# A change to a kernel

A Trainium2 kernel in Tile. Each change is traced through the code before it is run; then its result is given, and at the end why.

## The inputs

The reference program's inputs, by name, type and shape:

~~~text
x: float32 [8, 512, 256]
ctx_768: float32 [8, 512, 192]
g_xattn: float32 [1]
g_ffn: float32 [1]
L0_xattn_Wq: float32 [256, 256]
L0_xattn_bq: float32 [256]
L0_xattn_Wk: float32 [192, 256]
L0_xattn_bk: float32 [256]
L0_xattn_Wv: float32 [192, 256]
L0_xattn_bv: float32 [256]
L0_xattn_Wo: float32 [256, 256]
L0_xattn_bo: float32 [256]
L0_ffn_gate_weight: float32 [8, 256]
L0_ffn_w1: float32 [8, 1024, 256]
L0_ffn_b1: float32 [8, 1024]
L0_ffn_w2: float32 [8, 256, 1024]
L0_ffn_b2: float32 [8, 256]
~~~

## The kernel

This version passes the check below. Parts that the changes do not touch are left out, as marked.

~~~python
from contextlib import ExitStack
import numpy as np
import concourse.bass as bass
import concourse.tile as tile
from concourse import mybir
from concourse._compat import with_exitstack
from concourse.masks import make_identity
F32 = mybir.dt.float32
F32R = mybir.dt.float32r
I32 = mybir.dt.int32
AF = mybir.ActivationFunctionType
ALU = mybir.AluOpType
AX = mybir.AxisListType
PSUM = bass.MemoryType.PSUM
DRAM = bass.MemoryType.DRAM
B, S, D, CK = 8, 512, 256, 192
NH, DH = 16, 16
E, H = 8, 1024
P = 128
NT = B * S
NTT = NT // P
KTH = 4 * 256 * 6
SCALE = DH ** -0.5
CLAMP = 10000.0
NG = 2
CAP = 1792
def f32(ap):
    return ap.bitcast(F32)
@with_exitstack
def gated_block(ctx, tc, x, ctxT, gx, gf, Wq, bq, Wk, bk, Wv, bv, Wo, bo, gwT, w1T, b1T, w2T, b2, tri, before, total, inside, out):
    nc = tc.nc
    pe, act, dve, pool, sp = nc.tensor, nc.scalar, nc.vector, nc.gpsimd, nc.sync
    ar = ctx.enter_context(tc.tile_pool(name="ar", bufs=1))
    drp = ctx.enter_context(tc.tile_pool(name="drp", bufs=1, space=DRAM))
    dr2 = ctx.enter_context(tc.tile_pool(name="dr2", bufs=2, space=DRAM))
    ps_s = ctx.enter_context(tc.tile_pool(name="ps_s", bufs=3, space=PSUM))
    ps_x = ctx.enter_context(tc.tile_pool(name="ps_x", bufs=4, space=PSUM))
    ps_o = ctx.enter_context(tc.tile_pool(name="ps_o", bufs=1, space=PSUM))
    def ctile(shape, dt, name):
        return ar.tile(shape, dt, name=name, tag=name)
    NB = 3
    qs = [ctile([P, 8, S], F32R, f"qs{i}") for i in range(NB)]
    ks = [ctile([P, 4, S], F32R, f"ks{i}") for i in range(NB)]
    vs = [ctile([P, 4, NH, 32], F32, f"vs{i}") for i in range(2)]
    mxall = ctile([P, 2 * B, 32], F32, "mxall")
    ident = ctile([P, P], F32, "ident")
    make_identity(nc, ident)
    ones = ctile([P, P], F32, "ones")
    pool.memset(ones, 1.0)
    logits = ctile([P, NTT, E], F32, "logits")
# ... lines 51 to 56 stand in the diff
    xld = drp.tile([P, 2, NT], F32, name="xld")
    def split_w(raw, shape, name):
        hi, lo = ctile(shape, F32R, name + "h"), ctile(shape, F32R, name + "l")
        dve.tensor_copy(hi, raw)
        dve.tensor_tensor(lo, raw, f32(hi), ALU.subtract)
        return hi, lo
    def load_w(src, name):
        raw = ar.tile([P, 2, D], F32, name=name + "r", tag="wraw", bufs=2)
        act.dma_start(raw, src.rearrange("(c p) n -> p c n", p=P))
        return split_w(raw, [P, 2, D], name)
    def load_kv(src, name):
        raw = ar.tile([P, 2, D], F32, name=name + "r", tag="wraw", bufs=2)
        act.dma_start(raw[:, 0, :], src[0:P])
        act.dma_start(raw[0:64, 1, :], src[P:CK])
        act.dma_start(raw[64:P, 1, :], src[P:CK])
        hi, lo = split_w(raw, [P, 2, D], name)
        dve.memset(f32(lo)[64:P, 1, :], 0.0)
        return hi, lo
    def layernorm(src, name, eng=None):
        st = ar.tile([P, 4, 6], F32, name="st" + name, tag="st", bufs=2)
        mv = ar.tile([P, 4, 2], F32, name="mv" + name, tag="mv", bufs=2)
        for t in range(4):
            dve.bn_stats(st[:, t, :], src[:, t, :])
        for t in range(4):
            dve.bn_aggr(mv[:, t, :], st[:, t, :])
        v = ar.tile([P, 4], F32, name="v" + name, tag="v", bufs=2)
        r = ar.tile([P, 4], F32, name="r" + name, tag="r", bufs=2)
        u = ar.tile([P, 4], F32, name="u" + name, tag="u", bufs=2)
        nm = ar.tile([P, 4], F32, name="nm" + name, tag="nm", bufs=2)
        dve.tensor_scalar(v, mv[:, :, 1], 1e-5, None, ALU.add)
        sh = ar.tile([P, 4], I32, name="sh" + name, tag="sh", bufs=2)
        dve.tensor_scalar(sh, v.bitcast(I32), 1, None, ALU.logical_shift_right)
# ... lines 89 to 96 stand in the diff
        eng.tensor_scalar(nm, nm, -1.0, None, ALU.mult)
        xn = ar.tile([P, 4, D], F32, name="xn" + name, tag="xn")
        for t in range(4):
            act.activation(xn[:, t, :], src[:, t, :], AF.Identity, bias=nm[:, t : t + 1], scale=r[:, t : t + 1])
        return xn
    def transposed(xn, name, pst=ps_x, ptag="x"):
        hi = ar.tile([P, 2, S], F32R, name="h" + name, tag="xth")
        lo = ar.tile([P, 2, S], F32R, name="l" + name, tag="xtl")
        for c in range(2):
            pt = pst.tile([P, S], F32, name=f"pt{name}{c}", tag=ptag)
            for t in range(4):
                pe.transpose(pt[:, t * P : (t + 1) * P], xn[:, t, c * P : (c + 1) * P], ident)
            act.copy(hi[:, c, :], pt)
            dve.tensor_tensor(lo[:, c, :], pt, f32(hi[:, c, :]), ALU.subtract)
            yield
        return hi, lo
    FS, TS = 4, 1
    def iter_load(b):
        for _ in range(4):
            yield
        load(b)
    xbs, qds, kds, ods, raws, x2s = {}, {}, {}, {}, {}, {}
    def load(b):
        xb = xbs[b] = ar.tile([P, 4, D], F32, name=f"x{b}", tag="x", bufs=4)
        sp.dma_start(xb, x[b].rearrange("(t p) d -> p t d", p=P))
        c0 = ar.tile([P, S], F32, name=f"c0{b}", tag="c0")
        c1 = ar.tile([P, S], F32, name=f"c1{b}", tag="c1")
        sp.dma_start(c0, ctxT[b, 0:P])
        sp.dma_start(c1[0:64], ctxT[b, P:CK])
        sp.dma_start(c1[64:P], ctxT[b, P:CK])
        raws[b] = c0, c1
    def front(b):
        xb = xbs[b]
        c0, c1 = raws[b]
        c0h = ar.tile([P, S], F32R, name=f"c0h{b}", tag="c0h")
        c0l = ar.tile([P, S], F32R, name=f"c0l{b}", tag="c0l")
        c1x = ar.tile([P, S], F32R, name=f"c1x{b}", tag="c1x")
        xn = layernorm(xb, f"a{b}")
        pool.tensor_copy(c0h, c0)
        pool.tensor_tensor(c0l, c0, f32(c0h), ALU.subtract)
        pool.tensor_copy(c1x, c1)
        pool.tensor_tensor(c1x[64:P], c1[64:P], f32(c1x[64:P]), ALU.subtract)
        yield
        yield
        xth, xtl = yield from transposed(xn, f"xt{b}")
        qd = qds[b] = dr2.tile([2, 4, 2, 3, 16, S], F32, name=f"qd{b}", tag="qd")
        kd = kds[b] = dr2.tile([2, 4, 2, 3, 16, S], F32, name=f"kd{b}", tag="kd")
        for m in range(2):
# ... lines 145 to 147 left out
            for terms, bias, d, pieces, nm in ((kt, bks, kd, (0, 0, 1), "k"), (qt, bqs, qd, (0, 1, 0), "q")):
# ... lines 149 to 151 left out
                hl = ar.tile([P, 2, S], F32R, name=f"{nm}hl{b}{m}", tag=nm + "hl")
# ... lines 153 to 157 left out
        for _ in range(FS):
            yield
        vt = vs[b % 2]
        for t2 in range(2):
            pv = ps_x.tile([P, 2, D], F32, name=f"pv{b}{t2}", tag="x")
            for tt in range(2):
                ts_ = slice((2 * t2 + tt) * P, (2 * t2 + tt + 1) * P)
# ... lines 165 to 184 left out
    def maxima(g):
# ... lines 186 to 192 left out
        if hd == 7:
            pt = ps_x.tile([32, P], F32, name=f"pmt{h}", tag="x")
            pe.transpose(pt, mx, ident)
            mh = ar.tile([32, P], F32R, name=f"mh{h}", tag="mh")
            ml = ar.tile([32, P], F32R, name=f"ml{h}", tag="ml")
# ... lines 198 to 206 left out
    prs, pos, last = {}, {}, {}
    def scores(g):
        h, par, kt = g // 8, g // 4 % 2, g % 4
        q, k = qs[h % NB], ks[h % NB]
        pr = prs[g] = ar.tile([P, 4, S], F32, name=f"pr{g}", tag="pr", bufs=3)
        for i in range(4):
            pss = ps_s.tile([P, S], F32, name=f"pss{g}_{i}", tag="s")
# ... lines 214 to 234 left out
    def tail(b):
        pst, ptag = (ps_s, "s") if b == B - 1 else (ps_x, "x")
        xb, od = xbs[b], ods[b]
        eng = dve if b == B - 1 else pool
        sm = ar.tile([P, 64], F32, name=f"sm{b}", tag="sm", bufs=2)
# ... lines 240 to 243 left out
        oc = ar.tile([P, 2, S], F32, name=f"oc{b}", tag="oc")
        rc = ar.tile([P, 2, S], F32, name=f"rc{b}", tag="rc")
        for c in range(2):
            sp.dma_start(oc[:, c, :], od[c, :, :, 0:16, :].rearrange("i par d n -> (i par) d n"))
        for c in range(2):
            last["rc"] = sp.dma_start(rc[:, c, :], rd[c].rearrange("m (o n) -> m o n", o=1).broadcast_to([8, 16, S]))
# ... lines 250 to 252 left out
        for t in range(4):
            eng.tensor_tensor(xb[:, t, :], xb[:, t, :], tgbo, ALU.add)
        oh = ar.tile([P, 2, S], F32R, name=f"oh{b}", tag="oh")
        for c in range(2):
            eng.tensor_tensor(oc[:, c, :], oc[:, c, :], rc[:, c, :], ALU.mult)
            act.copy(oh[:, c, :], oc[:, c, :])
        ol = ar.tile([P, 2, S], F32R, name=f"ol{b}", tag="rc")
        for c in range(2):
            eng.tensor_tensor(ol[:, c, :], oc[:, c, :], f32(oh[:, c, :]), ALU.subtract)
        yield
        yield
        for t2 in range(2):
            pp = pst.tile([P, 2, D], F32, name=f"pp{b}{t2}", tag=ptag)
            for tt in range(2):
                ts_ = slice((2 * t2 + tt) * P, (2 * t2 + tt + 1) * P)
                terms = [(l[:, c, ts_], w[:, c, :]) for c in range(2) for l, w in ((oh, woh), (oh, wol), (ol, woh))]
                for i, (l, w) in enumerate(terms):
                    pe.matmul(pp[:, tt, :], l, w, start=i == 0, stop=i == len(terms) - 1)
            dve.scalar_tensor_tensor(
                xb[:, 2 * t2 : 2 * t2 + 2, :], pp, tg[:, 0:1], xb[:, 2 * t2 : 2 * t2 + 2, :], ALU.mult, ALU.add
            )
            yield
        if b < B // 2:
            sp.dma_start(x1d[b * S : (b + 1) * S].rearrange("(t p) d -> p t d", p=P), xb)
        xn2 = layernorm(xb, f"f{b}", eng)
        sp.dma_start(xn2d[b * S : (b + 1) * S].rearrange("(t p) d -> p t d", p=P), xn2)
        yield
        yield
        yield
        x2h, x2l = yield from transposed(xn2, f"x2{b}", pst, ptag)
        sp.dma_start(xhd[:, :, b * S : (b + 1) * S], f32(x2h))
        sp.dma_start(xld[:, :, b * S : (b + 1) * S], f32(x2l))
        x2s[b] = x2h, x2l
        yield
        pg = pst.tile([P, 4, E], F32, name=f"pg{b}", tag=ptag)
        for t in range(4):
            ts_ = slice(t * P, (t + 1) * P)
            terms = [(l[:, c, ts_], w[:, c, :]) for c in range(2) for l, w in ((x2h, gwh), (x2h, gwl), (x2l, gwh))]
            for i, (l, w) in enumerate(terms):
                pe.matmul(pg[:, t, :], l, w, start=i == 0, stop=i == len(terms) - 1)
        dve.tensor_copy(logits[:, 4 * b : 4 * b + 4, :], pg)
# ... lines 294 to 300 stand in the diff
        w2 = w2s[e] = ar.tile([P, 8, S], F32R, name=f"w2{e}", tag=f"qs{o}").rearrange("p (a b) (c d) -> p a (b c) d", a=2, d=D)
        b2s[e] = ar.tile([P, D], F32, name=f"b2{e}", tag="b2", bufs=2)
        sp.dma_start(b2s[e], b2[e : e + 1].broadcast_to([P, D]))
        for i in range(4):
            c, hs = i // 2, slice(i % 2 * 512, i % 2 * 512 + 512)
            raw = ar.tile([P, 2, D], F32, name=f"r1{e}{i}", tag="wraw", bufs=2).rearrange("p a d -> p (a d)")
# ... lines 307 to 312 stand in the diff
            raw = ar.tile([P, 2, D], F32, name=f"r2{e}{i}", tag="wraw", bufs=2)
# ... lines 314 to 319 stand in the diff
    def ffn(e, name, xh, xl, store, early=False):
        w1h, w1l, w2 = w1hs[e], w1ls[e], w2s[e]
        yps, ytag = (ps_x, "x") if e == 0 else (ps_s, "s")
        ys = [yps.tile([P, 2, D], F32, name=f"y{name}{i}", tag=ytag) for i in range(2)]
        for hc in range(8):
            hs = slice(hc * P, (hc + 1) * P)
            ph = ps_x.tile([P, S], F32, name=f"ph{name}{hc}", tag="x")
            terms = [(w[:, c, hs], xt[:, c, :]) for c in range(2) for w, xt in ((w1h, xh), (w1l, xh), (w1h, xl))]
            for i, (w, xt) in enumerate(terms):
                pe.matmul(ph, w, xt, start=i == 0, stop=i == len(terms) - 1)
            k = hcount[0] % 3
            hcount[0] += 1
            hf = ar.tile([P, S], F32, name=f"hf{name}{hc}", tag=HF[k])
            hh = ar.tile([P, S], F32R, name=f"hh{name}{hc}", tag=HH[k])
            hl = ar.tile([P, S], F32R, name=f"hl{name}{hc}", tag=HL[k])
# ... lines 335 to 341 stand in the diff
                for i, (h, a) in enumerate(((hh, 0), (hh, 1), (hl, 0))):
                    pe.matmul(y, h[:, tts], w2[:, a, hc, :], start=hc == 0 and i == 0 and tt % 2 == 0, stop=hc == 7 and i == 2 and tt % 2 == 1)
            yield
        ysb = ar.tile([P, 4, D], F32, name=f"ysb{name}", tag=("qhl", "khl")[ycount[0] % 2])
        ycount[0] += 1
        for i in range(2):
            part = ysb[:, 2 * i : 2 * i + 2, :]
            b2x = b2s[e].rearrange("p (o d) -> p o d", o=1).broadcast_to([P, 2, D])
            if early:
                act.copy(part, ys[i])
                pool.tensor_tensor(part, part, b2x, ALU.add)
            else:
                dve.tensor_tensor(part, ys[i], b2x, ALU.add)
        store(ysb)
    ycount = [0]
    dve.memset(f32(qs[0])[0:100], 0.0)
    dve.memset(f32(ks[0])[96:100], 1.0)
    load(0)
    sp.dma_start(b1s, b1T)
    sp.dma_start(graw[:, 0:1], gx.rearrange("(o e) -> o e", o=1).broadcast_to([P, 1]))
    sp.dma_start(graw[:, 1:2], gf.rearrange("(o e) -> o e", o=1).broadcast_to([P, 1]))
    act.activation(tg, graw, AF.Tanh)
    wkh, wkl = load_kv(Wk, "wk")
    wqh, wql = load_w(Wq, "wq")
    bqs, bks = ctile([P, 2], F32, "bqs"), ctile([P, 2], F32, "bks")
    act.dma_start(bqs, bq.rearrange("(c p) -> p c", p=P))
    act.dma_start(bks, bk.rearrange("(c p) -> p c", p=P))
    bvb, tgbo = ctile([P, D], F32, "bvb"), ctile([P, D], F32, "tgbo")
    wvh, wvl = load_kv(Wv, "wv")
    f0 = front(0)
    for _ in range(8):
        next(f0)
    pool.dma_start(bvb, bv.rearrange("(o d) -> o d", o=1).broadcast_to([P, D]))
    pool.dma_start(tgbo, bo.rearrange("(o d) -> o d", o=1).broadcast_to([P, D]))
# ... lines 376 to 381 left out
    for _ in f0:
        pass
    woh, wol = load_w(Wo, "wo")
    graw_w = ctile([P, 2, E], F32, "gwr")
    act.dma_start(graw_w, gwT.rearrange("(c p) e -> p c e", p=P))
    gwh, gwl = split_w(graw_w, [P, 2, E], "gw")
    pool.tensor_scalar(tgbo, tgbo, tg[:, 0:1], None, ALU.mult)
# ... lines 389 to 391 left out
    NR = 16 * B
    fronts = {16 * b - 24 - FS: b for b in range(1, B)}
    tails = {16 * b + 16 + TS: b for b in range(B)}
    running = []
    for g in range(-LEAD - FS, NR + 40):
        if g in fronts:
            b = fronts[g]
            running.append(front(b))
            if b + 1 < B:
                running.append(iter_load(b + 1))
        if g in tails:
            running.append(tail(tails[g]))
        if 0 <= g + LEAD < NR:
            maxima(g + LEAD)
        if 0 <= g < NR:
            scores(g)
        if 1 <= g < NR + 1:
            values(g - 1)
        if g >= 0 and g % 8 == 0 and g // 8 + 2 < 2 * B:
            stack(g // 8 + 2)
        if g == NR - 15:
            running.append(load_expert(0))
        for it in list(running):
            if next(it, 1) == 1:
                running.remove(it)
    assert not running
    lflat = logits.rearrange("p t e -> p (t e)")
    gates = ar.tile([P, D], F32, name="gates", tag="tgbo").rearrange("p (t e) -> p t e", e=E)
    kp = ar.tile([P, 2, D], F32, name="kp", tag="wql")
# ... lines 421 to 427 stand in the diff
    before_s = ar.tile([P, 2, D], F32, name="before", tag="wqh")
    for dst, src in ((tri_s, tri), (before_s, before), (total_s, total), (inside_s, inside)):
        sp.dma_start(dst, src)
    cmp_ = gates.rearrange("p t e -> p (t e)")
    def below(name, n):
        for j in range(n):
            dve.tensor_scalar(cmp_, lflat, f[:, j : j + 1].bitcast(F32), 0.0, ALU.is_lt, ALU.add, accum_out=cnt[:, j : j + 1])
# ... lines 435 to 458 stand in the diff
    tot = ctile([P, 2], F32, "tot")
    dve.tensor_copy(tot, pn)
    pr_ = ps_s.tile([P, NTT * E + NG * E], F32, name="prank", tag="s")
    rank, npg = pr_[:, 0 : NTT * E], pr_[:, NTT * E :]
    totb = [tot[:, i : i + 1].broadcast_to([P, P]) for i in range(2)]
    pe.matmul(rank, tri_s, kflat, start=True, stop=False)
    pe.matmul(rank, totb[0], before_s[:, 0, :], start=False, stop=False)
    pe.matmul(rank, totb[1], before_s[:, 1, :], start=False, stop=True)
    pe.matmul(npg, totb[0], total_s[:, 0, :], start=True, stop=False)
    pe.matmul(npg, totb[1], total_s[:, 1, :], start=False, stop=True)
    nk = ctile([P, NG * E], F32, "nk")
    dve.tensor_copy(nk, npg)
    place = ctile([P, NTT, E], I32, "place")
    fetch = ctile([P, NTT, E], I32, "fetch")
    v4 = "p (a g e) -> p a g e"
    dve.tensor_tensor(
        pa.rearrange(v4, g=NG, e=E),
        inside_s.rearrange("p (a g o) -> p a g o", g=NG, o=1).broadcast_to([P, NTT // NG, NG, E]),
        nk.rearrange("p (o g e) -> p o g e", o=1, g=NG).broadcast_to([P, NTT // NG, NG, E]),
        ALU.add,
    )
    dve.tensor_tensor(pa, pa, rank, ALU.subtract)
    dve.tensor_tensor(pb, rank, pa, ALU.subtract)
    dve.tensor_tensor(pb, pb, kflat, ALU.mult)
    dve.tensor_tensor(place.rearrange("p t e -> p (t e)"), pa, pb, ALU.add)
# ... lines 484 to 491 stand in the diff
        with tc.issue_after(last["rc"].ins):
            sp.dma_start(rows[i], xn2d[i * 2 * S : (i + 1) * 2 * S].rearrange("(u t p) d -> p u t d", p=P, u=2))
    accl = ar.tile([P, 8, S], F32, name="accl", tag="qs0").rearrange("p a (b d) -> p (a b) d", d=D)
    with tc.issue_after(last["rc"].ins):
        sp.dma_start(accl, x1d.rearrange("(t p) d -> p t d", p=P))
    def acc(t):
        return accl[:, t, :] if t < NTT // 2 else xbs[t // 4][:, t % 4, :]
    xcd = {(e, g): drp.tile([NT // NG, D], F32, name=f"xc{e}{g}") for e in range(1, E) for g in range(NG)}
    ycd = {(e, g): drp.tile([CAP, D], F32, name=f"yc{e}{g}") for e in range(1, E) for g in range(NG)}
# ... lines 501 to 514 stand in the diff
            sp.dma_start(yg, y0d[t2 * 2 * P : (t2 + 1) * 2 * P].rearrange("(t p) d -> p t d", p=P))
# ... lines 516 to 532 stand in the diff
        for g in range(NG):
            blocks += [(g, k + i) for i in range(min(4, NBK - k))]
    NTL = len(blocks) // 4
    def runs(j):
        r = []
        for i, (g, k) in enumerate(blocks[4 * j : 4 * j + 4]):
            if r and r[-1][0] == g:
                r[-1][2] += 1
            else:
                r.append([g, k, 1, i])
        return r
    def dview(t, k, n):
        return t[k * P : (k + n) * P].rearrange("(t p) d -> p t d", p=P)
    xcount = [0]
    def prepare(e, j):
        n = xcount[0] % 2
        xcount[0] += 1
        xc = ar.tile([P, 4, D], F32, name=f"xg{e}{j}", tag=("xn", "oc")[n])
        for g, k, m, i in runs(j):
            sp.dma_start(xc[:, i : i + m, :], dview(xcd[e, g], k, m))
        hi = ar.tile([P, 2, S], F32R, name=f"xgh{e}{j}", tag=("oh", "xth")[n])
        lo = ar.tile([P, 2, S], F32R, name=f"xgl{e}{j}", tag=("rc", "xtl")[n])
        for c in range(2):
            pt = ps_o.tile([P, S], F32, name=f"ptg{e}{j}{c}", tag="o")
            for t in range(4):
                pe.transpose(pt[:, t * P : (t + 1) * P], xc[:, t, c * P : (c + 1) * P], ident)
# ... lines 559 to 564 stand in the diff
    xq = ar.tile([P, 8, S], F32R, name="xq", tag="qs2").rearrange("p (i h c) n -> p i h c n", i=2, h=2)
    wload = None
    NE = 6
    for u in range(B):
        us = slice(u * S, (u + 1) * S)
        if u < 6:
            xh, xl = xq[:, u % 2, 0], xq[:, u % 2, 1]
        elif u == 6:
            xh = ar.tile([P, 2, S], F32R, name="x6h", tag="oh")
            xl = ar.tile([P, 2, S], F32R, name="x6l", tag="rc")
        else:
            xh, xl = x2s[u]
        if u < 7:
            sp.dma_start(f32(xh), xhd[:, :, us])
            sp.dma_start(f32(xl), xld[:, :, us])
        if u == 6:
            wload = load_expert(1)
        for hc, _ in enumerate(ffn(0, f"0_{u}_", xh, xl, lambda ysb: sp.dma_start(dview(y0d, 4 * u, 4), ysb), u < NE)):
            if wload and next(wload, 1) == 1:
                wload = None
            if u == B - 1 and hc == 3:
                nxt = prepare(1, 0)
    for e in range(1, E):
        todo = []
        if e == 1:
            todo += [(gather, 0, t2) for t2 in range(NTT // 2)]
        if e + 2 < E:
            todo += [(scatter, e + 2, t) for t in range(NTT)]
        wload = load_expert(e + 1) if e + 1 < E else None
        gdone = 0
        for j in range(NTL):
            xh, xl = nxt
            def store(ysb):
                for g, k, m, i in runs(j):
                    sp.dma_start(dview(ycd[e, g], k, m), ysb[:, i : i + m, :])
            for hc, _ in enumerate(ffn(e, f"{e}_{j}_", xh, xl, store)):
                if hc == 3 and (j + 1 < NTL or e + 1 < E):
# ... lines 602 to 618 stand in the diff
    a = {k: np.asarray(v) for k, v in inputs.items()}
    arrays = {
        "x": a["x"],
        "ctxT": a["ctx_768"].transpose(0, 2, 1),
        "gx": a["g_xattn"],
        "gf": a["g_ffn"],
        "Wq": a["L0_xattn_Wq"],
        "bq": a["L0_xattn_bq"],
        "Wk": a["L0_xattn_Wk"],
        "bk": a["L0_xattn_bk"],
        "Wv": a["L0_xattn_Wv"],
        "bv": a["L0_xattn_bv"],
        "Wo": a["L0_xattn_Wo"],
        "bo": a["L0_xattn_bo"],
        "gwT": a["L0_ffn_gate_weight"].T,
        "w1T": a["L0_ffn_w1"].transpose(0, 2, 1),
        "b1T": a["L0_ffn_b1"].reshape(E, H // P, P).transpose(2, 0, 1),
        "w2T": a["L0_ffn_w2"].transpose(0, 2, 1),
        "b2": a["L0_ffn_b2"],
    }
    t, n = np.arange(NTT * E) // E, np.arange(NTT * E) % E
    same = (n[:, None] == n[None, :]) & (t[:, None] % NG == t[None, :] % NG)
# ... lines 641 to 643 left out
    arrays["total"] = same[:, : NG * E].astype(np.float32).reshape(2, P, -1).transpose(1, 0, 2)
    arrays["inside"] = (np.arange(NTT)[None, :] // NG * P + p[:, None]).astype(np.float32)
    arrays = {k: np.ascontiguousarray(v) for k, v in arrays.items()}
    nc = bacc.Bacc("TRN2", target_bir_lowering=False, num_devices=1)
    args = [nc.dram_tensor(n, v.shape, mybir.dt.from_np(v.dtype), kind="ExternalInput").ap() for n, v in arrays.items()]
    args.append(nc.dram_tensor("out", (B, S, D), F32, kind="ExternalOutput").ap())
    with tile.TileContext(nc, schedule_with_timeline_sim=True) as tc:
        gated_block(tc, *args)
    r = run_bass_kernel_spmd(nc, [arrays], core_ids=[0])
    return r.results[0]["out"]
~~~

## The check

Each version is built for the chip and then run in the instruction-level simulator with its race detector on. The run must end, and the outputs must be finite and agree with the reference within bounds. A version can fail by a data race, a semaphore race, a deadlock, NaN or inf, wrong values, a read of memory that it has not written, or a refusal by the build. The simulator fills memory that was never written with NaN and refuses most reads of bytes that still belong to an earlier tile. Tile gives a tile its slot at its first write; tiles of one tag take their slots in the order in which the code first writes them, while other ready work may be reordered; a deadlock over slots is found when the kernel is built.

## Change 1, to the kernel above

~~~diff
--- before.py
+++ after.py
@@ -51,6 +51,7 @@
     b1s = ctile([P, E, H // P], F32, "b1s")
     tg = ctile([P, 2], F32, "tg")
     graw = ctile([P, 2], F32, "graw")
+    sq = ctile([P, E, 8], F32, "sq")
     x1d = drp.tile([NT // 2, D], F32, name="x1d")
     xn2d = drp.tile([NT, D], F32, name="xn2d")
     xhd = drp.tile([P, 2, NT], F32, name="xhd")
@@ -89,8 +90,8 @@
         dve.tensor_scalar(r.bitcast(I32), sh, -1.0, 1597463007.0, ALU.mult, ALU.add)
         eng = eng or pool
         for _ in range(3):
-            eng.tensor_tensor(u, r, r, ALU.mult)
-            eng.tensor_tensor(u, u, v, ALU.mult)
+            eng.tensor_tensor(u, r, v, ALU.mult)
+            eng.tensor_tensor(u, u, r, ALU.mult)
             eng.tensor_scalar(u, u, -0.5, 1.5, ALU.mult, ALU.add)
             eng.tensor_tensor(r, r, u, ALU.mult)
         eng.tensor_tensor(nm, mv[:, :, 0], r, ALU.mult)
@@ -294,7 +295,7 @@
         yield
     w1hs, w1ls, w2s, b2s = {}, {}, {}, {}
     def load_expert(e):
-        eng = dve if e == 1 else pool
+        eng = pool if e == 0 else dve
         o = 1 + e % 2
         w1h = w1hs[e] = ar.tile([P, 4, S], F32R, name=f"w1h{e}", tag=f"ks{o}").rearrange("p (c h) n -> p c (h n)", c=2)
         w1l = w1ls[e] = ar.tile([P, 4, S], F32R, name=f"w1l{e}", tag=f"vs{o - 1}").rearrange("p (c h) n -> p c (h n)", c=2)
@@ -307,6 +308,7 @@
             sp.dma_start(raw, w1T[e, c * P : (c + 1) * P, hs])
             eng.tensor_copy(w1h[:, c, hs], raw)
             eng.tensor_tensor(w1l[:, c, hs], raw, f32(w1h[:, c, hs]), ALU.subtract)
+            act.activation(raw, raw, AF.Square, accum_out=sq[:, e, i : i + 1])
             yield
         for i in range(4):
             cs = slice(2 * i, 2 * i + 2)
@@ -314,6 +316,7 @@
             sp.dma_start(raw, w2T[e].rearrange("(c p) d -> p c d", p=P)[:, cs])
             eng.tensor_copy(w2[:, 0, cs], raw)
             eng.tensor_tensor(w2[:, 1, cs], raw, f32(w2[:, 0, cs]), ALU.subtract)
+            act.activation(raw, raw, AF.Square, accum_out=sq[:, e, 4 + i : 5 + i])
             yield
     HF, HH, HL = ("c0", "c1", "wkh"), ("c0h", "c0l", "wkl"), ("c1x", "wvh", "wvl")
     hcount = [0]
@@ -335,7 +338,7 @@
             with tc.issue_after(last["exp"].ins):
                 act.activation(hf, ph, AF.Gelu_apprx_tanh, bias=b1s[:, e, hc : hc + 1])
             act.copy(hh, hf)
-            (pool if early else dve).tensor_tensor(hl, hf, f32(hh), ALU.subtract)
+            last["hl"] = (pool if early else dve).tensor_tensor(hl, hf, f32(hh), ALU.subtract)
             for tt in range(4):
                 tts = slice(tt * P, (tt + 1) * P)
                 y = ys[tt // 2][:, tt % 2, :]
@@ -421,7 +424,12 @@
     keep, pa = kp[:, 0, :].rearrange("p (t e) -> p t e", e=E), kp[:, 1, :]
     pb = ar.tile([P, D], F32, name="pb", tag="bvb")
     cnt, one = ctile([P, 4], F32, "cnt"), ctile([P, 4], F32, "one")
-    T, xm, inc, f = (ctile([P, n], I32, nm) for nm, n in (("T", 1), ("xm", 1), ("inc", 1), ("f", 3)))
+    txif = ctile([P, 6], I32, "txif")
+    T, xm, inc, f = (txif[:, i : i + n] for i, n in ((0, 1), (1, 1), (2, 1), (3, 3)))
+    good = ar.tile([P, 16], F32, name="good", tag="mh")
+    bad = ar.tile([P, 1], I32, name="bad", tag="ml")
+    b2m = ar.tile([P, E * D // P], F32, name="b2m", tag="sm", bufs=2)
+    sp.dma_start(b2m, b2.rearrange("e (a n) -> (e a) n", n=E * D // P))
     tri_s, total_s, inside_s = (
         ctile(sh, F32, n) for sh, n in (([P, P], "tri"), ([P, 2, NG * E], "total"), ([P, NTT], "inside"))
     )
@@ -435,24 +443,26 @@
         pc = ps_s.tile([P, 3], F32, name=name, tag="s")
         pe.matmul(pc[:, 0:n], ones, cnt[:, 0:n], start=True, stop=True)
         return pc[:, 0:n]
-    dve.memset(f, 0)
-    pc = below("pcs", 1)
-    dve.tensor_scalar(one[:, 0:1], pc, KTH - 0.5, None, ALU.is_lt)
-    dve.tensor_scalar(inc, one[:, 0:1], 1.0, -1.0, ALU.mult, ALU.add)
-    dve.tensor_scalar(xm, inc, -2147483648, None, ALU.bitwise_or)
-    dve.tensor_scalar(T, inc, -1, -2147483648, ALU.bitwise_xor, ALU.bitwise_and)
-    bits = [(b, 2) for b in range(29, 0, -2)] + [(0, 1)]
-    for bit, n in bits:
-        m = 2**n - 1
-        for j in range(m):
-            dve.scalar_tensor_tensor(f[:, j : j + 1], T, (j + 1) << bit, xm, ALU.bitwise_or, ALU.bitwise_xor)
-        pc = below(f"pc{bit}", m)
-        dve.tensor_scalar(one[:, 0:m], pc, KTH - 0.5, 0.0, ALU.is_lt, ALU.add, accum_out=cnt[:, 3:4])
-        dve.tensor_scalar(inc, cnt[:, 3:4], float(1 << bit), None, ALU.mult)
-        dve.tensor_tensor(T, T, inc, ALU.bitwise_or)
-    dve.tensor_tensor(f[:, 0:1], T, xm, ALU.bitwise_xor)
+    def threshold(tag):
+        dve.memset(f, 0)
+        pc = below(f"pcs{tag}", 1)
+        dve.tensor_scalar(one[:, 0:1], pc, KTH - 0.5, None, ALU.is_lt)
+        dve.tensor_scalar(inc, one[:, 0:1], 1.0, -1.0, ALU.mult, ALU.add)
+        dve.tensor_scalar(xm, inc, -2147483648, None, ALU.bitwise_or)
+        dve.tensor_scalar(T, inc, -1, -2147483648, ALU.bitwise_xor, ALU.bitwise_and)
+        bits = [(b, 2) for b in range(29, 0, -2)] + [(0, 1)]
+        for bit, n in bits:
+            m = 2**n - 1
+            for j in range(m):
+                dve.scalar_tensor_tensor(f[:, j : j + 1], T, (j + 1) << bit, xm, ALU.bitwise_or, ALU.bitwise_xor)
+            pc = below(f"pc{tag}{bit}", m)
+            dve.tensor_scalar(one[:, 0:m], pc, KTH - 0.5, 0.0, ALU.is_lt, ALU.add, accum_out=cnt[:, 3:4])
+            dve.tensor_scalar(inc, cnt[:, 3:4], float(1 << bit), None, ALU.mult)
+            dve.tensor_tensor(T, T, inc, ALU.bitwise_or)
+        dve.tensor_tensor(f[:, 0:1], T, xm, ALU.bitwise_xor)
+        dve.tensor_scalar(kflat, lflat, f[:, 0:1].bitcast(F32), None, ALU.is_ge)
     kflat = keep.rearrange("p t e -> p (t e)")
-    dve.tensor_scalar(kflat, lflat, f[:, 0:1].bitcast(F32), None, ALU.is_ge)
+    threshold("")
     pn = ps_s.tile([P, 2], F32, name="pn", tag="s")
     for i in range(2):
         pe.matmul(pn[:, i : i + 1], kflat[:, i * P : (i + 1) * P], ones[:, 0:1], start=True, stop=True)
@@ -484,8 +494,10 @@
     dve.tensor_tensor(pa, rank, kflat, ALU.mult)
     dve.tensor_scalar(fetch.rearrange("p t e -> p (t e)"), pa, CAP - 1.0, None, ALU.min)
     gflat = gates.rearrange("p t e -> p (t e)")
-    dve.tensor_tensor(gflat, lflat, kflat, ALU.mult)
-    dve.tensor_scalar(gflat, gflat, tg[:, 1:2], None, ALU.mult)
+    def gate():
+        dve.tensor_tensor(gflat, lflat, kflat, ALU.mult)
+        dve.tensor_scalar(gflat, gflat, tg[:, 1:2], None, ALU.mult)
+    gate()
     rows = [ar.tile([P, 4, S], F32, name=f"rows{i}", tag=t, bufs=n) for i, (t, n) in enumerate((("pr", 3),) * 3 + (("ks0", 1),))]
     rows = [r.rearrange("p (u a) (b d) -> p u (a b) d", u=2, d=D) for r in rows]
     for i in range(4):
@@ -501,14 +513,15 @@
     y0d = drp.tile([NT, D], F32, name="y0d")
     def scatter(e, t):
         with ExitStack() as order:
-            if e > 1:
-                order.enter_context(tc.issue_after(last["scatter", e - 1].ins))
-            last["scatter", e] = pool.indirect_dma_start(
+            if "pool" in last:
+                order.enter_context(tc.issue_after(last["pool"].ins))
+            last["pool"] = pool.indirect_dma_start(
                 out=xcd[e, t % NG][:, :],
                 out_offset=bass.IndirectOffsetOnAxis(ap=place[:, t, e : e + 1], axis=0),
                 in_=rows[t // 8][:, t // 4 % 2, t % 4, :],
                 in_offset=None,
             )
+    pending = []
     def gather(e, t2):
         yg = ar.tile([P, 2, D], F32, name=f"yg{e}{t2}", tag=("wqh", "wql", "woh", "wol")[t2 % 4])
         if e == 0:
@@ -516,17 +529,26 @@
         for i in range(2):
             t = 2 * t2 + i
             if e:
-                pool.indirect_dma_start(
-                    out=yg[:, i, :],
-                    out_offset=None,
-                    in_=ycd[e, t % NG][0 : min(CAP, P * (t // NG + 1)), :],
-                    in_offset=bass.IndirectOffsetOnAxis(ap=fetch[:, t, e : e + 1], axis=0),
-                )
-            dve.scalar_tensor_tensor(acc(t), yg[:, i, :], gates[:, t, e : e + 1], acc(t), ALU.mult, ALU.add)
-        if e == E - 1 and t2 % 2:
-            u = t2 // 2
-            src = accl[:, 4 * u : 4 * u + 4, :] if u < B // 2 else xbs[u]
-            sp.dma_start(out[u].rearrange("(t p) d -> p t d", p=P), src)
+                with tc.issue_after(last["pool"].ins):
+                    last["pool"] = pool.indirect_dma_start(
+                        out=yg[:, i, :],
+                        out_offset=None,
+                        in_=ycd[e, t % NG][0 : min(CAP, P * (t // NG + 1)), :],
+                        in_offset=bass.IndirectOffsetOnAxis(ap=fetch[:, t, e : e + 1], axis=0),
+                    )
+        pending.append((e, t2, yg, hcount[0]))
+    def accumulate(wait):
+        while pending and hcount[0] - pending[0][3] >= wait:
+            e, t2, yg, _ = pending.pop(0)
+            with tc.issue_after(last["hl"].ins):
+                for i in range(2):
+                    t = 2 * t2 + i
+                    dve.scalar_tensor_tensor(acc(t), yg[:, i, :], gates[:, t, e : e + 1], acc(t), ALU.mult, ALU.add)
+            if e == E - 1 and t2 % 2:
+                u = t2 // 2
+                src = accl[:, 4 * u : 4 * u + 4, :] if u < B // 2 else xbs[u]
+                sp.dma_start(out[u].rearrange("(t p) d -> p t d", p=P), src)
+    AW = 4
     NBK = CAP // P
     blocks = []
     for k in range(0, NBK, 4):
@@ -559,6 +581,208 @@
             act.copy(hi[:, c, :], pt)
             dve.tensor_tensor(lo[:, c, :], pt, f32(hi[:, c, :]), ALU.subtract)
         return hi, lo
+    def verdict():
+        tests = (
+            (mxall.rearrange("p h n -> p (h n)"), ALU.is_le, CLAMP / SCALE),
+            (mxall.rearrange("p h n -> p (h n)"), ALU.is_ge, -(CLAMP - 125.0) / SCALE),
+            (lflat, ALU.is_le, 3e38),
+            (lflat, ALU.is_ge, -3e38),
+            (nk[:, 1:E], ALU.is_le, float(CAP)),
+            (nk[:, E + 1 : 2 * E], ALU.is_le, float(CAP)),
+            (sq.rearrange("p e i -> p (e i)"), ALU.is_le, 1e18),
+            (b1s.rearrange("p e c -> p (e c)"), ALU.is_le, 1e9),
+            (b1s.rearrange("p e c -> p (e c)"), ALU.is_ge, -1e9),
+            (b2m, ALU.is_le, 1e9),
+            (b2m, ALU.is_ge, -1e9),
+        )
+        trash = ar.tile([P, S], F32, name="trash", tag="c1")
+        every = 0
+        for i, (src, op, lim) in enumerate(tests):
+            n = src.shape[1]
+            every += n * P
+            dve.tensor_scalar(trash[:, 0:n], src, lim, 0.0, op, ALU.add, accum_out=good[:, i : i + 1])
+        n = len(tests)
+        dve.tensor_reduce(good[:, n : n + 1], good[:, 0:n], AX.X, ALU.add)
+        pv = ps_o.tile([P, 1], F32, name="verdict", tag="o")
+        pe.matmul(pv, ones, good[:, n : n + 1], start=True, stop=True)
+        dve.tensor_scalar(bad, pv, every - 0.5, None, ALU.is_lt)
+    def anything():
+        g2 = ar.tile([P, 8, S], F32, name="wsl", tag="qs0").rearrange("p a n -> p (a n)")
+        wos = g2[:, 0:512].rearrange("p (c n) -> p c n", c=2)
+        gws = g2[:, 512 : 512 + 16].rearrange("p (c n) -> p c n", c=2)
+        bos = g2[:, 528 : 528 + D]
+        sp.dma_start(wos, Wo.rearrange("(c p) n -> p c n", p=P))
+        sp.dma_start(gws, gwT.rearrange("(c p) e -> p c e", p=P))
+        sp.dma_start(bos, bo.rearrange("(o d) -> o d", o=1).broadcast_to([P, D]))
+        nans = g2[:, 1024 : 1024 + 64].rearrange("p (h t) -> p h t", t=4)
+        od_ = drp.tile([NT, D], F32, name="od_")
+        nd = drp.tile([B * NH, P, 4], F32, name="nd")
+        xtd = drp.tile([P, 2, NT], F32, name="xtd")
+        x1e = drp.tile([NT, D], F32, name="x1e")
+        ld = drp.tile([NT, E], F32, name="ld")
+        gd = drp.tile([E, NT], F32, name="gd")
+        rowv = "(t p) d -> p t d"
+        def turned(src, name):
+            t = ar.tile([P, 2, S], F32, name=name, tag="xth")
+            for c in range(2):
+                pt = ps_x.tile([P, S], F32, name=f"{name}p{c}", tag="x")
+                for i in range(4):
+                    pe.transpose(pt[:, i * P : (i + 1) * P], src[:, i, c * P : (c + 1) * P], ident)
+                act.copy(t[:, c, :], pt)
+            return t
+        with tc.For_i(0, B, 1) as b:
+            xb = ar.tile([P, 4, D], F32, name="xa", tag="x", bufs=4)
+            sp.dma_start(xb, x[bass.ds(b, 1)].rearrange("o (t p) d -> p (o t) d", p=P))
+            cx = ar.tile([P, 2, S], F32, name="cxa", tag="oc")
+            sp.dma_start(cx[:, 0, :], ctxT[bass.ds(b, 1), 0:P].rearrange("o p n -> p (o n)"))
+            sp.dma_start(cx[0:64, 1, :], ctxT[bass.ds(b, 1), P:CK].rearrange("o p n -> p (o n)"))
+            xt = turned(layernorm(xb, "xa"), "xta")
+            with tc.For_i(0, NH, 1) as h:
+                hs = bass.ds(h * DH, DH)
+                w = ar.tile([P, 3, 2, DH], F32, name="wa", tag="c0")
+                bb = ar.tile([P, 2], F32, name="ba", tag="c0h")
+                bvh = ar.tile([P, DH], F32, name="bva", tag="c0l")
+                sp.dma_start(w[:, 0], Wq[:, hs].rearrange("(c p) n -> p c n", p=P))
+                for i, wd in ((1, Wk), (2, Wv)):
+                    sp.dma_start(w[:, i, 0], wd[0:P, hs])
+                    sp.dma_start(w[0:64, i, 1], wd[P:CK, hs])
+                sp.dma_start(bb[0:DH, 0:1], bq[hs].rearrange("(d o) -> d o", o=1))
+                sp.dma_start(bb[0:DH, 1:2], bk[hs].rearrange("(d o) -> d o", o=1))
+                sp.dma_start(bvh, bv[hs].rearrange("(o d) -> o d", o=1).broadcast_to([P, DH]))
+                qk = ar.tile([P, 2, S], F32, name="qka", tag="xtl")
+                for i, (src, rows1) in enumerate(((xt, P), (cx, 64))):
+                    pq = ps_x.tile([P, S], F32, name=f"pqa{i}", tag="x")
+                    pe.matmul(pq[0:DH], w[:, i, 0], src[:, 0], start=True, stop=False)
+                    pe.matmul(pq[0:DH], w[0:rows1, i, 1], src[0:rows1, 1], start=False, stop=True)
+                    act.activation(qk[0:DH, i], pq[0:DH], AF.Identity, bias=bb[0:DH, i : i + 1])
+                va = ar.tile([P, 4, DH], F32, name="va", tag="c1")
+                for t in range(4):
+                    ts_ = slice(t * P, (t + 1) * P)
+                    pv = ps_x.tile([P, DH], F32, name=f"pva{t}", tag="x")
+                    pe.matmul(pv, cx[:, 0, ts_], w[:, 2, 0], start=True, stop=False)
+                    pe.matmul(pv, cx[0:64, 1, ts_], w[0:64, 2, 1], start=False, stop=True)
+                    dve.tensor_tensor(va[:, t], pv, bvh, ALU.add)
+                oa = ar.tile([P, 4, DH], F32, name="oa", tag="c1x")
+                na = ar.tile([P, 4], F32, name="na", tag="wkh")
+                st = ar.tile([P, 8], F32, name="sta", tag="wkl")
+                for t in range(4):
+                    pss = ps_s.tile([P, S], F32, name=f"psa{t}", tag="s")
+                    pe.matmul(pss, qk[0:DH, 0, t * P : (t + 1) * P], qk[0:DH, 1], start=True, stop=True)
+                    sc = ar.tile([P, 2, S], F32, name=f"sca{t}", tag="oh")
+                    pr = ar.tile([P, 2, S], F32, name=f"pra{t}", tag="rc")
+                    act.copy(sc[:, 0], pss)
+                    dve.tensor_tensor(sc[:, 1], sc[:, 0], sc[:, 0], ALU.is_equal)
+                    dve.tensor_reduce(na[:, t : t + 1], sc[:, 1], AX.X, ALU.add)
+                    dve.tensor_scalar(sc[:, 0], sc[:, 0], SCALE, CLAMP, ALU.mult, ALU.min)
+                    dve.tensor_scalar(sc[:, 0], sc[:, 0], -CLAMP, None, ALU.max)
+                    dve.tensor_reduce(st[:, 0:1], sc[:, 0], AX.X, ALU.max)
+                    dve.tensor_scalar(st[:, 1:2], st[:, 0:1], -1.0, None, ALU.mult)
+                    act.activation(pr[:, 0], sc[:, 0], AF.Exp, bias=st[:, 1:2])
+                    dve.tensor_reduce(st[:, 2:3], pr[:, 0], AX.X, ALU.add)
+                    dve.reciprocal(st[:, 3:4], st[:, 2:3])
+                    dve.tensor_scalar(pr[:, 0], pr[:, 0], st[:, 3:4], None, ALU.mult)
+                    pt = ps_x.tile([P, S], F32, name=f"pta{t}", tag="x")
+                    for i in range(4):
+                        pe.transpose(pt[:, i * P : (i + 1) * P], pr[:, 0, i * P : (i + 1) * P], ident)
+                    act.copy(pr[:, 1], pt)
+                    po = ps_o.tile([P, DH], F32, name=f"poa{t}", tag="o")
+                    for i in range(4):
+                        pe.matmul(po, pr[:, 1, i * P : (i + 1) * P], va[:, i], start=i == 0, stop=i == 3)
+                    dve.tensor_copy(oa[:, t], po)
+                sp.dma_start(od_[bass.ds(b * S, S), hs].rearrange(rowv, p=P), oa)
+                sp.dma_start(nd[bass.ds(b * NH + h, 1)].rearrange("o p t -> p (o t)"), na)
+        nall = ar.tile([P, B * NH, 4], F32, name="nall", tag="x", bufs=4)
+        sp.dma_start(nall, nd.rearrange("h p t -> p h t"))
+        dve.tensor_reduce(good[:, 0:1], nall.rearrange("p h t -> p (h t)"), AX.X, ALU.add)
+        pn_ = ps_o.tile([P, 1], F32, name="pnan", tag="o")
+        pe.matmul(pn_, ones, good[:, 0:1], start=True, stop=True)
+        dve.tensor_scalar(bad, pn_, float(B * NH * S) * S - S / 2, None, ALU.is_lt)
+        with tc.If(nc.values_load(bad[0:1, 0:1], min_val=0, max_val=1) > 0):
+            wv_ = ar.tile([P, 2, D], F32, name="wva", tag="oh")
+            bv_ = ar.tile([P, D], F32, name="bvu", tag="c0")
+            sp.dma_start(wv_[:, 0], Wv[0:P])
+            sp.dma_start(wv_[0:64, 1], Wv[P:CK])
+            sp.dma_start(bv_, bv.rearrange("(o d) -> o d", o=1).broadcast_to([P, D]))
+            with tc.For_i(0, B, 1) as b:
+                cx = ar.tile([P, 2, S], F32, name="cxu", tag="oc")
+                sp.dma_start(cx[:, 0, :], ctxT[bass.ds(b, 1), 0:P].rearrange("o p n -> p (o n)"))
+                sp.dma_start(cx[0:64, 1, :], ctxT[bass.ds(b, 1), P:CK].rearrange("o p n -> p (o n)"))
+                vu = ar.tile([P, 4, D], F32, name="vu", tag="x", bufs=4)
+                for t in range(4):
+                    ts_ = slice(t * P, (t + 1) * P)
+                    pv = ps_x.tile([P, D], F32, name=f"pvu{t}", tag="x")
+                    pe.matmul(pv, cx[:, 0, ts_], wv_[:, 0], start=True, stop=False)
+                    pe.matmul(pv, cx[0:64, 1, ts_], wv_[0:64, 1], start=False, stop=True)
+                    dve.tensor_tensor(vu[:, t], pv, bv_, ALU.add)
+                    dve.tensor_scalar(vu[:, t], vu[:, t], 1.0 / S, None, ALU.mult)
+                pu = ps_o.tile([P, D], F32, name="pu", tag="o")
+                for t in range(4):
+                    pe.matmul(pu, ones, vu[:, t], start=t == 0, stop=t == 3)
+                ou = ar.tile([P, 4, D], F32, name="ou", tag="xn")
+                for t in range(4):
+                    dve.tensor_copy(ou[:, t], pu)
+                sp.dma_start(od_[bass.ds(b * S, S)].rearrange(rowv, p=P), ou)
+        with tc.For_i(0, B, 1) as b:
+            bs = bass.ds(b * S, S)
+            xb = ar.tile([P, 4, D], F32, name="xe", tag="x", bufs=4)
+            sp.dma_start(xb, x[bass.ds(b, 1)].rearrange("o (t p) d -> p (o t) d", p=P))
+            ob = ar.tile([P, 4, D], F32, name="obe", tag="oc")
+            sp.dma_start(ob, od_[bs].rearrange(rowv, p=P))
+            ot = turned(ob, "ote")
+            for t in range(4):
+                pp = ps_x.tile([P, D], F32, name=f"ppe{t}", tag="x")
+                for c in range(2):
+                    pe.matmul(pp, ot[:, c, t * P : (t + 1) * P], wos[:, c], start=c == 0, stop=c == 1)
+                dve.tensor_tensor(ob[:, t], pp, bos, ALU.add)
+                dve.scalar_tensor_tensor(xb[:, t], ob[:, t], tg[:, 0:1], xb[:, t], ALU.mult, ALU.add)
+            sp.dma_start(x1e[bs].rearrange(rowv, p=P), xb)
+            xt = turned(layernorm(xb, "xe"), "xte")
+            sp.dma_start(xtd[:, :, bs], xt)
+            le = ar.tile([P, 4, E], F32, name="le", tag="c0")
+            for t in range(4):
+                pg = ps_x.tile([P, E], F32, name=f"pge{t}", tag="x")
+                for c in range(2):
+                    pe.matmul(pg, xt[:, c, t * P : (t + 1) * P], gws[:, c], start=c == 0, stop=c == 1)
+                dve.tensor_copy(le[:, t], pg)
+            sp.dma_start(ld[bs].rearrange(rowv, p=P), le)
+        sp.dma_start(logits, ld.rearrange(rowv, p=P))
+        threshold("e")
+        gate()
+        for e in range(E):
+            sp.dma_start(gd[e : e + 1].rearrange("o (t p) -> p (o t)", p=P), gates[:, :, e])
+        with tc.For_i(0, B, 1) as u:
+            us = bass.ds(u * S, S)
+            ac = ar.tile([P, 4, D], F32, name="ace", tag="oh")
+            xt = ar.tile([P, 2, S], F32, name="xtf", tag="xth")
+            sp.dma_start(ac, x1e[us].rearrange(rowv, p=P))
+            sp.dma_start(xt, xtd[:, :, us])
+            with tc.For_i(0, E, 1) as e:
+                es = bass.ds(e, 1)
+                w1 = ar.tile([P, 4, S], F32, name="w1e", tag="ks0").rearrange("p (c h) n -> p c (h n)", c=2)
+                w2 = ar.tile([P, 4, S], F32, name="w2e", tag="vs0").rearrange("p c (h d) -> p (c h) d", d=D)
+                b1e = ar.tile([P, H // P], F32, name="b1e", tag="c0l")
+                b2e = ar.tile([P, D], F32, name="b2e", tag="c0h")
+                ge = ar.tile([P, 4], F32, name="ge", tag="c1x")
+                sp.dma_start(w1, w1T[es].rearrange("o (c p) h -> p (o c) h", p=P))
+                sp.dma_start(w2, w2T[es].rearrange("o (c p) d -> p (o c) d", p=P))
+                sp.dma_start(b1e, b1T[:, es].rearrange("p o c -> p (o c)"))
+                sp.dma_start(b2e, b2[es].broadcast_to([P, D]))
+                sp.dma_start(ge, gd[es, us].rearrange("o (t p) -> p (o t)", p=P))
+                ys = [ps_s.tile([P, 2, D], F32, name=f"ye{i}", tag="s") for i in range(2)]
+                for hc in range(8):
+                    ph = ps_x.tile([P, S], F32, name=f"phe{hc}", tag="x")
+                    for c in range(2):
+                        pe.matmul(ph, w1[:, c, hc * P : (hc + 1) * P], xt[:, c], start=c == 0, stop=c == 1)
+                    hf = ar.tile([P, S], F32, name=f"hfe{hc}", tag=HF[hc % 2])
+                    act.activation(hf, ph, AF.Gelu_apprx_tanh, bias=b1e[:, hc : hc + 1])
+                    for t in range(4):
+                        y = ys[t // 2][:, t % 2, :]
+                        pe.matmul(y, hf[:, t * P : (t + 1) * P], w2[:, hc], start=hc == 0 and t % 2 == 0, stop=hc == 7 and t % 2 == 1)
+                for t in range(4):
+                    y = ar.tile([P, D], F32, name=f"yb{t}", tag="b2", bufs=2)
+                    dve.tensor_tensor(y, ys[t // 2][:, t % 2, :], b2e, ALU.add)
+                    dve.scalar_tensor_tensor(ac[:, t], y, ge[:, t : t + 1], ac[:, t], ALU.mult, ALU.add)
+            sp.dma_start(out[bass.ds(u, 1)].rearrange("o (t p) d -> p (o t) d", p=P), ac)
     for e in (1, 2):
         for t in range(NTT):
             scatter(e, t)
@@ -602,17 +826,23 @@
                     nxt = prepare(e, j + 1) if j + 1 < NTL else prepare(e + 1, 0)
                 if j and wload and next(wload, 1) == 1:
                     wload = None
-                for _ in range(1):
-                    if todo:
-                        fn, *args = todo.pop(0)
-                        fn(*args)
+                accumulate(AW)
+                if todo:
+                    fn, *args = todo.pop(0)
+                    fn(*args)
             ready = min(min(k for g2, k in [b for b in blocks[4 * j + 4 :] if b[0] == g] + [(g, NTT)]) for g in range(NG)) * NG
             if e > 0:
                 while gdone * 2 + 2 <= min(ready, NTT):
                     todo.append((gather, e, gdone))
                     gdone += 1
+        if e == E - 1:
+            verdict()
         for fn, *args in todo:
             fn(*args)
+            if e == E - 1:
+                accumulate(0)
+    with tc.If(nc.values_load(bad[0:1, 0:1], min_val=0, max_val=1) > 0):
+        anything()
 def kernel(**inputs):
     import concourse.bacc as bacc
     from concourse.bass_utils import run_bass_kernel_spmd
~~~

### Trace

1. The hunks, in order.
   - `sq` [P, 8, 8] is added to `ar`.
   - The Newton step in `layernorm` is reassociated.
   - `load_expert` runs on DVE for every e except 0, and two ScalarE `Square` activations write `sq`.
   - The `hl` instruction is recorded in `last["hl"]`.
   - `T, xm, inc, f` become slices of `txif`; `good` (tag "mh"), `bad` (tag "ml") and `b2m` (tag "sm") are new.
   - The threshold search becomes `threshold(tag)`, which includes the write of `kflat`; the gate product becomes `gate()`.
   - `scatter` and `gather` chain through `last["pool"]`; accumulation moves to `pending`/`accumulate(wait)`.
   - `verdict()` and `anything()` are added.
   - The expert loop calls `accumulate(AW)`, and at e=7 `verdict()`; a closing `tc.If` traces `anything()`.

2. Newton step. `u = r*v`, then `u = u*r`, gives r²v up to rounding. `u` is written before it is read. Closed.

3. `sq`. Is every element that `verdict` reads written? `accum_out=sq[:, e, i : i + 1]` covers 0..3 and `sq[:, e, 4 + i : 5 + i]` covers 4..7; `load_expert` runs for e = 0, then 1, then e+1 up to 7. All 64 columns are written. `act.activation(raw, raw, ...)` overwrites `raw` after the two reads by `eng`, a write after read that Tile orders. Closed.

4. Small tiles. `good` is 64 bytes in the "mh" slot of 512, and `bad` 4 bytes in "ml". `b2m` is [128, 16], and `b2` of 8x256 views as 128 rows of 16, so the shapes agree. `f` columns 3..5 of `txif` are cleared by `dve.memset(f, 0)`, and `xm`, `inc`, `T` are written before use. Closed.

5. `verdict`. The widths are 512, 512, 256, 256, 7, 7, 64, 64, 64, 16, 16, a sum of 1774; times 128 that is 227072, exact in fp32. `trash` has 512 columns and the widest source has 512. `good[:, 11:12]` lies within 16 columns. The matmul has an [P, 128] stationary operand and one moving column, into a `ps_o` tile. The writes of `mxall` are in omitted lines.

6. Deferred accumulation: can a gather tile need a slot held by an accumulate traced later? The tag is `("wqh", "wql", "woh", "wol")[t2 % 4]`, one buffer each. Steady state: a gather stamped at hcount H is popped by `accumulate(AW)` at H+4, before the gather of t2+4 in that trip.
   - The e=1 tail: 16 + 32 entries at the start, four more after each of j=1, 3, 5 and 6, and 56 pops. Eight gathers, t2 = 8..15, then run in the trailing `for fn, *args in todo` with no accumulate, since e is not 7.
   - So yg(1,12) on "wqh" follows yg(1,8), whose accumulate is traced at e=2, hc=3.
   - Is that a cycle? That accumulate hangs on `last["hl"]` of e=2, on DVE. Expert 2 needs its weights (now split on DVE), and `xcd[2, g]`, scattered before the loop. None of these waits on gather 12, so it merely stalls the Pool chain.
   - For e=2: 44 entries against 56 pops, then t2 = 12..15 on four free tags. For e=7: `accumulate(0)` follows each call.
   Closed.

7. `anything()` reaches back to older tiles; which of them share a tag with later ones?
   - `logits`, `cnt`, `one`, `txif`, `ident`, `ones`, `tg` have private tags.
   - `gates` has tag "tgbo", with no later tile of that tag on the printed lines.
   - `kflat = keep.rearrange(...)`, and `keep` is `kp[:, 0, :]`, where `kp = ar.tile([P, 2, D], F32, name="kp", tag="wql")`.

   The tag "wql" has one buffer: `ar` is made with `bufs=1` and the call gives none.

8. Who accesses `kp`, and when? `threshold("")` first writes it through `dve.tensor_scalar(kflat, lflat, ..., ALU.is_ge)`. Then come the rank matmul, `pa`, and `gate()`. Before the change, the last printed access was the gate product, ahead of any gather. After it, `anything()` calls `threshold("e")`, which again writes `kflat`, then `gate()`, which reads it. The body of a `tc.If` is traced whatever `bad` holds, so these are accessors of `kp` at the very end of the program.

9. Who needs that slot in between? `todo += [(gather, 0, t2) ...]` at e=1 runs gather(0, 1), whose `yg` has tag "wql". Its first write is `sp.dma_start(yg, y0d[...])`. The slot frees only when `kp` is released, and the release depends on all accessors, including those inside the closing If.

10. Can the If body run first? Its instructions are scheduled as one unit.
    - It takes `g2` on tag "qs0", the slot of `accl`. `accl` is released only after its accumulates, among them t = 2 and 3, which read yg(0,1)[:, 0..1].
    - It also takes `xa` on "x", where `xbs[4..7]` live until their accumulates and stores of `out` are done.
    - Its condition reads `bad`, from `verdict`.

    So yg(0,1) waits for `kp`, `kp` waits for the If body, the If body waits for `accl`, and `accl` waits for yg(0,1). The cycle is closed on every schedule. Reordering other ready work cannot break it, because "wql" has no second buffer and `kp` precedes `yg` in first-write order.

11. Could it surface as a read of another tile's data instead? That would need `kp`'s slot to be handed over while `kp` still has an accessor; release depends on all accessors, so the slot is withheld. Other "wql" gathers (t2 = 5, 9, 13) queue behind the same tile. `before_s` on "wqh" is not touched by `threshold` or `gate`, so that tag is free.

12. Remaining places in `anything()`. `qk[0:DH]`, `cx[0:64, 1]` and `w[0:64, i, 1]` are read only where written. `nall` takes 2048 bytes of an "x" slot of 4096. Nothing fails earlier there.

13. Weighing. The cycle through tag "wql" is met while the kernel is built, before any data is simulated, and does not depend on `bad`. The deferred gathers, the verdict sums and the small tiles closed. The forecast is a slot deadlock reported by the build.

Verdict before the run: it deadlocks (chance of passing: 5 in 100).

### Result

The version deadlocked.

~~~text
DeadlockException: Deadlock detected!
Tile yg01_8731 (needed by I-8732, InstDMACopy from kernel.py::528) is waiting for a slot of tag 'wql' of pool 'ar' (bufs=1); all of that tag's slots are held by kp_6483.
Tile b26_16439 (needed by I-16440, InstDMACopy from kernel.py::304) is waiting for a slot of tag 'b2' of pool 'ar' (bufs=2); all of that tag's slots are held by b24_12729, b25_14584.
Tile r162_16507 (needed by I-16508, InstDMACopy from kernel.py::308) is waiting for a slot of tag 'wraw' of pool 'ar' (bufs=2); all of that tag's slots are held by r160_16441, r161_16474.
Tile w1h6_16436 (needed by I-16443, InstTensorCopy from kernel.py::309) is waiting for a slot of tag 'ks1' of pool 'ar' (bufs=1); all of that tag's slots are held by w1h4_12726.
If the tiles on a line above must be live at the same time, raise bufs= for their tag or give some of them another tag.
  line 880, in kernel: with tile.TileContext(nc, schedule_with_timeline_sim=True) as tc:
~~~

## Trying a fix

Steps 7 to 10 found it: kp_6483 holds the one "wql" buffer for the closing If, so yg01_8731 starves. Later "wql" gathers then stop the Pool chain before expert 4's scatters; b24_12729 and w1h4_12726 stay held, and b26_16439, w1h6_16436, r162_16507 queue behind.

~~~diff
--- before.py
+++ after.py
@@ -444,5 +444,5 @@
         pe.matmul(pc[:, 0:n], ones, cnt[:, 0:n], start=True, stop=True)
         return pc[:, 0:n]
-    def threshold(tag):
+    def threshold(tag, kf):
         dve.memset(f, 0)
         pc = below(f"pcs{tag}", 1)
@@ -461,7 +461,7 @@
             dve.tensor_tensor(T, T, inc, ALU.bitwise_or)
         dve.tensor_tensor(f[:, 0:1], T, xm, ALU.bitwise_xor)
-        dve.tensor_scalar(kflat, lflat, f[:, 0:1].bitcast(F32), None, ALU.is_ge)
+        dve.tensor_scalar(kf, lflat, f[:, 0:1].bitcast(F32), None, ALU.is_ge)
     kflat = keep.rearrange("p t e -> p (t e)")
-    threshold("")
+    threshold("", kflat)
     pn = ps_s.tile([P, 2], F32, name="pn", tag="s")
     for i in range(2):
@@ -495,8 +495,8 @@
     dve.tensor_scalar(fetch.rearrange("p t e -> p (t e)"), pa, CAP - 1.0, None, ALU.min)
     gflat = gates.rearrange("p t e -> p (t e)")
-    def gate():
-        dve.tensor_tensor(gflat, lflat, kflat, ALU.mult)
+    def gate(kf):
+        dve.tensor_tensor(gflat, lflat, kf, ALU.mult)
         dve.tensor_scalar(gflat, gflat, tg[:, 1:2], None, ALU.mult)
-    gate()
+    gate(kflat)
     rows = [ar.tile([P, 4, S], F32, name=f"rows{i}", tag=t, bufs=n) for i, (t, n) in enumerate((("pr", 3),) * 3 + (("ks0", 1),))]
     rows = [r.rearrange("p (u a) (b d) -> p u (a b) d", u=2, d=D) for r in rows]
@@ -747,6 +747,7 @@
             sp.dma_start(ld[bs].rearrange(rowv, p=P), le)
         sp.dma_start(logits, ld.rearrange(rowv, p=P))
-        threshold("e")
-        gate()
+        ke = ar.tile([P, D], F32, name="ke", tag="wql")
+        threshold("e", ke)
+        gate(ke)
         for e in range(E):
             sp.dma_start(gd[e : e + 1].rearrange("o (t p) -> p (o t)", p=P), gates[:, :, e])
~~~

The last access of kp is again ahead of every gather, so yg01 gets its slot. The new tile ke takes 1024 bytes of the 2048-byte "wql" slot after the last gather, adding no SBUF. The main risk is a second fault hidden so far: the large If with nested loops, its register loads, or the e=1 tail, where gather 12 waits for an accumulate of expert 2. None shows as a cycle, so passing is likelier than not. Chance of passing: 70 in 100.

The patched version passed the check.

The run confirms that `kp` alone closed the cycle, since both calls of `threshold` and `gate` remain; the patched version was not run on a chip. It does not show that the closing If's body was executed. "an accumulate of expert 2" is false: gather 12 waits for the accumulate of gather(1, 8), which adds expert 1's rows and is traced, and issued after an `hl` instruction, in expert 2's loop. The patch cures the fault for the check. A private tag for `ke` would break the cycle too, but would not fit: it takes 1024 more bytes per partition, and the tags of `ar` already sum to about 208 KiB.

## Why change 1 failed

A slot is freed only after every accessor of its tile, and accessors are counted as the code is traced, whether or not a branch is taken. The rule comes from Tile's release step and is borne out by the message. Before the change the mask's last printed access was the gate product, traced ahead of the first gather, so the single buffer could pass on. A helper that closes over the mask took that protection away. The late access could not come first either, since the If body needs the slot of `accl`, which is held for the accumulates that read yg01.

On a chip. The build stops while the instructions are being ordered, so no program exists and nothing reaches a chip.

The trace in hindsight. The forecast was right, by the reported cause. Steps 7 to 10 decided it, and the message's first line names the pair they found.

Step 5 left the writes of `mxall` to omitted lines. The patched version keeps the deferred accumulates and the verdict sums and passed, so the check refused neither. The pass does not show that the sums chose the right branch, since a wrong sum could send the kernel into `anything()`, which writes all of `out` again.

To carry over. When a change adds a late access to an earlier tile, directly or through a helper that closes over it, list that tile's tag and buffer count. Then check whether the tiles of that tag first written between the old last access and the new one run out of buffers, and whether the new access depends on work that needs the tile kept waiting.
